# A change to a kernel

A Trainium2 kernel in Tile. Each change is traced through the code before it is run; then its result is given, and at the end why.

## The inputs

From the reference program:

~~~python
kernel_name = 'mk_prb_d1_jaxref_r4_b26716'
_drawn_inputs = setup_inputs
def setup_inputs(seed: int=0):
    np.random.seed(seed)
    _w = jnp.asarray
    def _L0_attn_setup():
        import jax, jax.numpy as jnp
        import numpy as np
        import math
        D_MODEL = 512
        NUM_HEADS = 16
        HEAD_DIM = D_MODEL // NUM_HEADS
        key = jax.random.key(seed)
        k_x, k_wqkv, k_bqkv, k_wo, k_bo = jax.random.split(key, 5)
        B, S = (2, 512)
        scale = 1.0 / math.sqrt(D_MODEL)
        return {'x': jax.random.normal(k_x, (B, S, D_MODEL), dtype=jnp.float32), 'w_qkv': jax.random.normal(k_wqkv, (3 * D_MODEL, D_MODEL), dtype=jnp.float32) * scale, 'b_qkv': jax.random.normal(k_bqkv, (3 * D_MODEL,), dtype=jnp.float32) * 0.01, 'w_out': jax.random.normal(k_wo, (D_MODEL, D_MODEL), dtype=jnp.float32) * scale, 'b_out': jax.random.normal(k_bo, (D_MODEL,), dtype=jnp.float32) * 0.01}
    _L0_attn_in = _L0_attn_setup()
    def _L0_ffn_setup():
        import jax, jax.numpy as jnp
        import numpy as np
        HIDDEN = 512
        INTER = 1408
        B, S = (2, 512)
        def _ternary(key, shape):
            return jax.random.randint(key, shape, -1, 2).astype(jnp.float32)
        key = jax.random.key(seed)
        ks = jax.random.split(key, 7)
        x = jax.random.normal(ks[0], (B, S, HIDDEN), dtype=jnp.float32)
        gate_w = _ternary(ks[1], (INTER, HIDDEN))
        up_w = _ternary(ks[2], (INTER, HIDDEN))
        down_w = _ternary(ks[3], (HIDDEN, INTER))
        gate_s = jax.random.uniform(ks[4], (INTER,), minval=0.01, maxval=0.1, dtype=jnp.float32)
        up_s = jax.random.uniform(ks[5], (INTER,), minval=0.01, maxval=0.1, dtype=jnp.float32)
        down_s = jax.random.uniform(ks[6], (HIDDEN,), minval=0.01, maxval=0.1, dtype=jnp.float32)
        return {'x': x, 'gate_w': gate_w, 'up_w': up_w, 'down_w': down_w, 'gate_s': gate_s, 'up_s': up_s, 'down_s': down_s}
    _L0_ffn_in = _L0_ffn_setup()
    _d = {'L0_attn_x': _L0_attn_in['x'], 'L0_attn_w_qkv': _L0_attn_in['w_qkv'], 'L0_attn_b_qkv': _L0_attn_in['b_qkv'], 'L0_attn_w_out': _L0_attn_in['w_out'], 'L0_attn_b_out': _L0_attn_in['b_out'], 'L0_ffn_gate_w': _L0_ffn_in['gate_w'], 'L0_ffn_up_w': _L0_ffn_in['up_w'], 'L0_ffn_down_w': _L0_ffn_in['down_w'], 'L0_ffn_gate_s': _L0_ffn_in['gate_s'], 'L0_ffn_up_s': _L0_ffn_in['up_s'], 'L0_ffn_down_s': _L0_ffn_in['down_s']}
    _x0 = _d['L0_attn_x']
    _d['L0_attn_x'] = jax.random.normal(jax.random.fold_in(jax.random.key(seed), 1), (16, 512, 512), dtype=_x0.dtype)
    del _x0
    return _d
def setup_inputs(seed=0):
    import zlib
    import numpy as np
    out = dict(_drawn_inputs(seed))
    spreads = {}
    factors = {'L0_attn_b_qkv': 8.0, 'L0_attn_b_out': 8.0}
    for name, (base, spread) in spreads.items():
        noise = np.random.default_rng([zlib.crc32(name.encode()), seed]).standard_normal(out[name].shape)
        drawn = base * np.exp(spread * noise) if base else spread * noise
        out[name] = jnp.asarray(drawn.astype(out[name].dtype))
    for name, factor in factors.items():
        out[name] = (out[name] * factor).astype(out[name].dtype)
    return out
~~~

## The kernel

This version passes the check below. Parts that the changes do not touch are left out, as marked.

~~~python
import math
from contextlib import ExitStack
import concourse.bass as bass
import concourse.tile as tile
from concourse import mybir
from concourse.masks import make_identity
from concourse._compat import with_exitstack
F16 = mybir.dt.float16
F32 = mybir.dt.float32
I32 = mybir.dt.int32
AF = mybir.ActivationFunctionType
ALU = mybir.AluOpType
AX = mybir.AxisListType
PSUM = bass.MemoryType.PSUM
NB, S, D = 16, 512, 512
H, HD = 16, 32
I = 1408
P = 128
KC = D // P
IC = I // P
NT = S // P
NG = H // 4
EPS = 1e-5
KROW = 99
def newton_rsqrt(nc, y, v, t):
    yi = y.bitcast(I32)
    nc.vector.tensor_scalar(yi, v.bitcast(I32), 1, None, ALU.logical_shift_right)
    nc.vector.tensor_scalar(yi, yi, -1, 0x5F3759DF, ALU.mult, ALU.add)
    for _ in range(3):
        nc.vector.scalar_tensor_tensor(t, v, -0.5, y, ALU.mult, ALU.mult)
        nc.vector.tensor_tensor(t, t, y, ALU.mult)
        nc.vector.scalar_tensor_tensor(y, t, 1.5, y, ALU.add, ALU.mult)
@with_exitstack
def fast_path(ctx, tc, good, x, wqkvT, bqk, bv, woT, bo, wgT, wuT, wdT, gs, us, dsc, out):
    nc = tc.nc
    pool = lambda name, **kw: ctx.enter_context(tc.tile_pool(name=name, bufs=1, **kw))
# ... lines 37 to 46 stand in the diff
    make_identity(nc, ident)
    ident16 = cp.tile([P, P], F16, name="ident16")
    nc.vector.tensor_copy(ident16, ident)
    sel = cp.tile([32, 4, P], F16, name="sel")
    sel16 = cp.tile([32, 16], F32, name="sel16")
    nc.vector.tensor_tensor(sel16, ident[0:32, 0:16], ident[0:32, 16:32], ALU.add)
    nc.vector.tensor_copy(
        sel.rearrange("p i (j d) -> p (i j) d", j=4), sel16.unsqueeze(2).to_broadcast([32, 16, 32])
    )
    mask = cp.tile([P, 512], mybir.dt.bfloat16, name="mask")
    nc.gpsimd.memset(mask, 0.0)
    nc.gpsimd.affine_select(
        mask[:, 384:512], mask[:, 384:512], [[-1, P]], ALU.is_ge, -1e30, base=0, channel_multiplier=1
    )
    bqk_c = cp.tile([P, 8], F32, name="bqk_c")
    nc.sync.dma_start(bqk_c, bqk)
    nc.vector.tensor_scalar(bqk_c[:, 0:4], bqk_c[:, 0:4], 16.0 / math.sqrt(HD), None, ALU.mult)
    nc.vector.tensor_scalar(bqk_c[:, 4:8], bqk_c[:, 4:8], 8.0, None, ALU.mult)
    bv_b = cp.tile([P, 512], F32, name="bv_b")
    nc.sync.dma_start(bv_b, bv.partition_broadcast(P))
    nc.vector.tensor_scalar(bv_b, bv_b, 32.0, None, ALU.mult)
    bo_b = cp.tile([P, 512], F32, name="bo_b")
    nc.sync.dma_start(bo_b, bo.partition_broadcast(P))
    ds_b = cp.tile([P, 512], F32, name="ds_b")
    nc.sync.dma_start(ds_b, dsc.partition_broadcast(P))
    flags = cp.tile([P, 48], F32, name="flags")
    vmin = cp.tile([P, NT], F32, name="vmin")
    nc.gpsimd.memset(vmin, 3e38)
    gsus = tmp32("gsus")
    gs_c, us_c = gsus[:, 0:IC], gsus[:, IC : 2 * IC]
    nc.sync.dma_start(gs_c, gs)
    nc.sync.dma_start(us_c, us)
    def absmax(col, src, axis=AX.X):
        nc.vector.tensor_reduce(flags[:, col : col + 1], src, axis, ALU.max, apply_absolute_value=True)
    absmax(42, bqk_c[:, 0:4])
    absmax(43, bqk_c[:, 4:8])
    absmax(44, bv_b)
    absmax(45, gs_c)
    absmax(46, us_c)
    gt_c = cp.tile([P, IC], F32, name="gt_c")
    nc.vector.tensor_scalar(gt_c, gs_c, 2.0 ** -11, None, ALU.mult)
    gu_c = cp.tile([P, IC], F32, name="gu_c")
    nc.vector.scalar_tensor_tensor(gu_c, gs_c, 2.0 ** -17, us_c, ALU.mult, ALU.mult)
    NS = 2
    QSt = [cp.tile([P, 4, 512], F16, name=f"QS{n}") for n in range(NS)]
    KSt = [cp.tile([P, 4, 512], F16, name=f"KS{n}") for n in range(NS)]
    for n in range(NS):
        nc.gpsimd.memset(KSt[n][96:99], 2.0 ** -9)
        nc.gpsimd.memset(KSt[n][96:98], 4.0)
        nc.gpsimd.memset(KSt[n][96:97], 8192.0)
    wq_h = cp.tile([P, KC, 3 * D], F16, name="wq_h")
    wq_l = cp.tile([P, KC, 3 * D], F16, name="wq_l")
    wo_h = cp.tile([P, KC, D], F16, name="wo_h")
    wo_l = cp.tile([P, KC, D], F16, name="wo_l")
    wg = cp.tile([P, KC, I], F16, name="wg")
    wu = cp.tile([P, KC, I], F16, name="wu")
    wd = cp.tile([P, IC, D], F16, name="wd")
    def load_split(src, h, l, name):
        n = src.shape[1]
        t = tmp32(name)
        nc.sync.dma_start(t[:, :n], src)
        nc.scalar.mul(h, t[:, :n], 256.0)
        nc.vector.scalar_tensor_tensor(l, t[:, :n], 256.0, h, ALU.mult, ALU.subtract)
    def load_exact(src, h, col, name):
        n = src.shape[1]
        t = tmp32(name)
        nc.sync.dma_start(t[:, :n], src)
        nc.scalar.copy(h, t[:, :n])
        nc.vector.scalar_tensor_tensor(
            t[:, :n], t[:, :n], 1.0, h, ALU.mult, ALU.not_equal, accum_out=flags[:, col : col + 1]
        )
    def load_wqkv(part):
        for kc in range(KC):
            load_split(
                wqkvT[kc * P : (kc + 1) * P, part * 512 : part * 512 + 512],
                wq_h[:, kc, part * 512 : part * 512 + 512],
                wq_l[:, kc, part * 512 : part * 512 + 512],
                f"wst_{part}_{kc}",
            )
    def load_wo():
        for kc in range(KC):
            load_split(woT[kc * P : (kc + 1) * P, :], wo_h[:, kc, :], wo_l[:, kc, :], f"wo_{kc}")
    def load_gu(c0):
        c1 = min(c0 + 512, I)
        for kc in range(KC):
            load_exact(wgT[kc * P : (kc + 1) * P, c0:c1], wg[:, kc, c0:c1], 3 * kc + c0 // 512, f"wg_{kc}_{c0}")
            load_exact(wuT[kc * P : (kc + 1) * P, c0:c1], wu[:, kc, c0:c1], 12 + 3 * kc + c0 // 512, f"wu_{kc}_{c0}")
# ... lines 134 to 191 stand in the diff
        for which in (0, 1):
            h, l = st[b].pop(("qk", g, which))
# ... lines 194 to 394 stand in the diff
        m = cp.tile([48, 1], F32, name="flag_max")
        nc.vector.tensor_reduce(m, ps[:48, :P], AX.X, ALU.max)
        ps1 = mm("flagR")
        nc.tensor.transpose(ps1[:1, :48], m, ident[:48, :48])
        lim = tmp32("limits")[:1, :144].rearrange("o (k n) -> o k n", k=3)
        lo, hi, ok = lim[:, 0, :], lim[:, 1, :], lim[:, 2, :]
        nc.gpsimd.memset(lo, -3e38)
        nc.gpsimd.memset(lo[:, 38:42], 4.0)
        nc.gpsimd.memset(lo[:, 45:47], 2.0 ** -6)
        nc.gpsimd.memset(hi, 0.0)
        nc.gpsimd.memset(hi[:, 35:38], 1.0)
        nc.gpsimd.memset(hi[:, 38:42], 256.0)
        nc.gpsimd.memset(hi[:, 42:43], 64 * 16.0 / math.sqrt(HD))
        nc.gpsimd.memset(hi[:, 43:44], 64 * 8.0)
        nc.gpsimd.memset(hi[:, 44:45], 64 * 32.0)
        nc.gpsimd.memset(hi[:, 45:47], 0.12)
        nc.gpsimd.memset(hi[:, 47:48], -(2.0 ** -40))
        nc.vector.tensor_tensor(lo, ps1[:1, :48], lo, ALU.is_ge)
        nc.vector.tensor_tensor(hi, ps1[:1, :48], hi, ALU.is_le)
        nc.vector.tensor_tensor(ok, lo, hi, ALU.mult)
# ... lines 415 to 495 stand in the diff
    pool = lambda name, n, **kw: ctx.enter_context(tc.tile_pool(name=name, bufs=n, **kw))
    cp, wk, tp = pool("g_const", 1), pool("g_work", 1), pool("g_tmp", 2)
    pp = pool("g_psum", 2, space=PSUM)
    mm = lambda name: pp.tile([P, 512], F32, tag="mm", name=name)
    ident = cp.tile([P, P], F32, name="g_ident")
    make_identity(nc, ident)
    mask = cp.tile([P, 512], F32, name="g_mask")
    nc.gpsimd.memset(mask, 0.0)
    nc.gpsimd.affine_select(
        mask[:, 384:512], mask[:, 384:512], [[-1, P]], ALU.is_ge, -3e38, base=0, channel_multiplier=1
    )
    wq_s = cp.tile([P, KC, 3 * D], F32, name="g_wq")
    wo_s = cp.tile([P, KC, D], F32, name="g_wo")
    wg_s = cp.tile([P, KC, I], F32, name="g_wg")
    wu_s = cp.tile([P, KC, I], F32, name="g_wu")
    wd_s = cp.tile([P, IC, D], F32, name="g_wd")
    for dst, src in ((wq_s, wqkvT), (wo_s, woT), (wg_s, wgT), (wu_s, wuT), (wd_s, wdT)):
        nc.sync.dma_start(dst, src.rearrange("(k p) f -> p k f", p=P))
    b_c = cp.tile([P, 8], F32, name="g_bqk")
    gs_c = cp.tile([P, IC], F32, name="g_gs")
    us_c = cp.tile([P, IC], F32, name="g_us")
    for dst, src in ((b_c, bqk), (gs_c, gs), (us_c, us)):
        nc.sync.dma_start(dst, src)
    bv_b = cp.tile([P, 512], F32, name="g_bv")
    bo_b = cp.tile([P, 512], F32, name="g_bo")
    ds_b = cp.tile([P, 512], F32, name="g_ds")
    for dst, src in ((bv_b, bv), (bo_b, bo), (ds_b, dsc)):
        nc.sync.dma_start(dst, src.partition_broadcast(P))
    with tc.For_i(0, NB, 1) as b:
        xT = wk.tile([P, KC, 512], F32, name="g_xT")
        qk = wk.tile([P, 8, 512], F32, name="g_qk")
        v = wk.tile([P, NT, 512], F32, name="g_v")
        o = wk.tile([P, KC, 512], F32, name="g_o")
        hd = wk.tile([P, IC, 512], F32, name="g_hd")
        for tb in range(NT):
            xc = tp.tile([P, 512], F32, name=f"g_x{tb}", tag="t")
            nc.sync.dma_start(xc, x[bass.ds(b, 1), tb * P : (tb + 1) * P, :].rearrange("o p f -> (o p) f"))
            bs = tp.tile([P, 6], F32, name=f"g_bs{tb}", tag="bs")
            mv = tp.tile([P, 2], F32, name=f"g_mv{tb}", tag="mv")
            r = tp.tile([P, 3], F32, name=f"g_r{tb}", tag="r")
            nc.vector.bn_stats(bs, xc)
            nc.vector.bn_aggr(mv, bs)
            nc.vector.tensor_scalar(r[:, 0:1], mv[:, 1:2], EPS, None, ALU.add)
            newton_rsqrt(nc, r[:, 1:2], r[:, 0:1], r[:, 2:3])
            nc.vector.tensor_scalar(xc, xc, mv[:, 0:1], r[:, 1:2], ALU.subtract, ALU.mult)
            ps = mm(f"g_tr{tb}")
            for kc in range(KC):
                nc.tensor.transpose(ps[:, kc * P : (kc + 1) * P], xc[:, kc * P : (kc + 1) * P], ident)
            nc.scalar.copy(
                xT[:, :, tb * P : (tb + 1) * P], ps.rearrange("p (k n) -> p k n", k=KC)
            )
        for c in range(8):
            ps = mm(f"g_qk{c}")
            for kc in range(KC):
                nc.tensor.matmul(
                    ps, wq_s[:, kc, c * P : (c + 1) * P], xT[:, kc, :], start=(kc == 0), stop=(kc == KC - 1)
                )
            nc.scalar.activation(qk[:, c, :], ps, AF.Identity, bias=b_c[:, c : c + 1])
        for tb in range(NT):
            ps = mm(f"g_v{tb}")
            for kc in range(KC):
                nc.tensor.matmul(
                    ps,
                    xT[:, kc, tb * P : (tb + 1) * P],
                    wq_s[:, kc, 2 * D : 3 * D],
                    start=(kc == 0),
                    stop=(kc == KC - 1),
                )
            nc.vector.tensor_tensor(v[:, tb, :], ps, bv_b, ALU.add)
        for c in range(KC):
            av = pp.tile([P, 512], F32, tag="av", name=f"g_av{c}")
            for j in range(4):
                rows = slice(32 * j, 32 * j + 32)
                for i in range(NT):
                    n = (i + 1) * P
                    tag = f"{c}_{j}_{i}"
                    ps = mm(f"g_s{tag}")
# ... lines 573 to 580 left out
                    sc = tp.tile([P, 512], F32, tag="t", name=f"g_sc{tag}")
                    m = tp.tile([P, 2], F32, tag="m", name=f"g_m{tag}")
                    nc.vector.scalar_tensor_tensor(
                        sc[:, :n], ps[:, :n], 1.0 / math.sqrt(HD), mask[:, 512 - n :], ALU.mult, ALU.add
# ... lines 585 to 608 left out
        for ic in range(IC):
            pss = []
# ... lines 611 to 623 left out
        for tb in range(NT):
# ... lines 625 to 632 left out
            xr = tp.tile([P, 512], F32, tag="pT", name=f"g_xr{tb}")
# ... lines 634 to 650 left out
def kernel(**inputs):
# ... lines 652 to 677 left out
    for (name, v) in feeds:
        v = np.ascontiguousarray(v)
        arrays["in_" + name] = v
        aps.append(nc.dram_tensor("in_" + name, v.shape, mybir.dt.from_np(v.dtype), kind="ExternalInput").ap())
    o = nc.dram_tensor("out_0", (NB, S, D), F32, kind="ExternalOutput").ap()
    with tile.TileContext(nc, schedule_with_timeline_sim=True) as tc:
        _program(tc, dict(zip((n for n, _ in feeds), aps)), o)
    r = run_bass_kernel_spmd(nc, [arrays], core_ids=[0])
    return r.results[0]["out_0"]
~~~

## The check

Each version is built for the chip and then run in the instruction-level simulator with its race detector on. The run must end, and the outputs must be finite and agree with the reference within bounds. A version can fail by a data race, a semaphore race, a deadlock, NaN or inf, wrong values, a read of memory that it has not written, or a refusal by the build. The simulator fills memory that was never written with NaN and refuses most reads of bytes that still belong to an earlier tile. Tile gives a tile its slot at its first write; tiles of one tag take their slots in the order in which the code first writes them, while other ready work may be reordered; a deadlock over slots is found when the kernel is built. The race detector takes semaphore waits and drains, with what follows from them, as order. Queue order serves between TensorE's matmuls and transposes, except in the row-tile case below; on another engine it does not order a compute instruction's write after an earlier compute instruction's read, whatever the distance. It also counts as data races, when nothing orders them, two engines on one PSUM bank and 32-partition quadrant, reads included; two matmuls from different row tiles of one tiling mode into one bank and quadrant; and two Pool instructions in which different Q7 cores both read or both write the same 16 partitions, the cores being counted from each operand's start partition. A wait on an engine's compute instruction covers its earlier compute instructions. Most reads of SBUF or PSUM bytes last written under another tensor's name are refused, padding included.

## Change 1, to the kernel above

~~~diff
--- before.py
+++ after.py
@@ -37,10 +37,10 @@
     cp = pool("const")
     wk = pool("work")
     pp = pool("psum", space=PSUM)
-    def tmp32(name):
-        return wk.tile([P, 512], F32, tag="tmp32", name=name, bufs=8)
+    def tmp32(name, tag="tmp32", bufs=4):
+        return wk.tile([P, 512], F32, tag=tag, name=name, bufs=bufs)
     def tmp16(name):
-        return wk.tile([P, 512], F16, tag="tmp16", name=name, bufs=5)
+        return wk.tile([P, 512], F16, tag="tmp16", name=name, bufs=4)
     def mm(name, dt=F32):
         return pp.tile([P, 512], dt, tag="mm", name=name, bufs=3)
     ident = cp.tile([P, P], F32, name="ident")
@@ -134,58 +134,105 @@
     def load_wd():
         for ic in range(IC):
             load_exact(wdT[ic * P : (ic + 1) * P, :], wd[:, ic, :], 24 + ic, f"wd_{ic}")
-    st = {}
-    def ln_stats(b):
-        xs = []
-        mv = wk.tile([P, NT, 2], F32, tag="mv", name=f"mv_{b}", bufs=2)
-        bs = wk.tile([P, NT, 6], F32, tag="bs", name=f"bs_{b}", bufs=1)
+    events = []
+    def at(when, fn, *a):
+        events.append((when, len(events), fn, a))
+    class Fill:
+        def __init__(self):
+            self.items, self.total = [], 0.0
+        def pe(self, dur, fn, *a):
+            self.items.append((dur, fn, a))
+            self.total += dur
+        def after(self, lag, fn, *a):
+            self.items.append((None, fn, a, lag))
+        def place(self, t0, length):
+            t, k = t0, length / max(self.total, 1e-9)
+            for it in self.items:
+                if it[0] is None:
+                    at(t + it[3], it[1], *it[2])
+                else:
+                    at(t, it[1], *it[2])
+                    t += it[0] * k
+    def mm_group(f, ps, ops, piece=4):
+        n = len(ops)
+        def run(k0, k1):
+            for k in range(k0, k1):
+                l, r = ops[k]()
+                nc.tensor.matmul(ps(), l, r, start=(k == 0), stop=(k == n - 1))
+        for k0 in range(0, n, piece):
+            k1 = min(k0 + piece, n)
+            f.pe(0.2135 * (k1 - k0), run, k0, k1)
+    class Lazy:
+        def __init__(self, make):
+            self.make, self.t = make, None
+        def __call__(self):
+            if self.t is None:
+                self.t = self.make()
+            return self.t
+    st = [dict() for _ in range(NB)]
+    grp = {}
+    def ln_load(b):
+        s = st[b]
+        s["xs"] = []
         for tb in range(NT):
             xc = wk.tile([P, 512], F32, tag="xc", name=f"xc_{b}_{tb}", bufs=4)
             nc.sync.dma_start(xc, x[b, tb * P : (tb + 1) * P, :])
-            nc.vector.bn_stats(bs[:, tb, :], xc)
-            nc.vector.bn_aggr(mv[:, tb, :], bs[:, tb, :])
-            xs.append(xc)
-        sm = lambda n, dt=F32: wk.tile([P, NT], dt, tag="ln_" + n, name=f"ln_{n}_{b}", bufs=2)
-        v, y, t = sm("v"), sm("y"), sm("t")
-        nc.vector.tensor_scalar(v, mv[:, :, 1], EPS, 2.0 ** -20, ALU.add, ALU.mult)
-        nc.vector.tensor_tensor(vmin, vmin, mv[:, :, 1], ALU.min)
+            s["xs"].append(xc)
+        s["mv"] = wk.tile([P, NT, 2], F32, tag="mv", name=f"mv_{b}", bufs=2)
+        s["bs"] = wk.tile([P, NT, 6], F32, tag="bs", name=f"bs_{b}", bufs=1)
+    def ln_stat(b, tb):
+        s = st[b]
+        nc.vector.bn_stats(s["bs"][:, tb, :], s["xs"][tb])
+        nc.vector.bn_aggr(s["mv"][:, tb, :], s["bs"][:, tb, :])
+    def ln_rstd(b):
+        s = st[b]
+        v, y, t = (wk.tile([P, NT], F32, tag="ln_" + n, name=f"ln_{n}_{b}", bufs=1) for n in "vyt")
+        nc.vector.tensor_scalar(v, s["mv"][:, :, 1], EPS, 2.0 ** -20, ALU.add, ALU.mult)
+        nc.vector.tensor_tensor(vmin, vmin, s["mv"][:, :, 1], ALU.min)
         newton_rsqrt(nc, y, v, t)
-        for tb in range(NT):
-            nc.vector.tensor_scalar(
-                xs[tb], xs[tb], mv[:, tb, 0:1], y[:, tb : tb + 1], ALU.subtract, ALU.mult
-            )
-        st[b] = dict(xs=xs)
-        st[b]["xh"] = wk.tile([P, KC, 512], F16, tag="xh", name=f"xh_{b}", bufs=2)
-        st[b]["xl"] = wk.tile([P, KC, 512], F16, tag="xl", name=f"xl_{b}", bufs=2)
-    def ln_tr(b, kc):
-        s = st[b]
-        ps = mm(f"lnT_{b}_{kc}")
-        for tb in range(NT):
-            nc.tensor.transpose(
-                ps[:, tb * P : (tb + 1) * P], s["xs"][tb][:, kc * P : (kc + 1) * P], ident
-            )
-        nc.scalar.copy(s["xh"][:, kc, :], ps)
-        nc.vector.tensor_tensor(s["xl"][:, kc, :], ps, s["xh"][:, kc, :], ALU.subtract)
-    def qk_proj(b, g, which):
+        s["rstd"] = y
+    def ln_norm(b, tb):
+        s = st[b]
+        xc = s["xs"][tb]
+        nc.vector.tensor_scalar(
+            xc, xc, s["mv"][:, tb, 0:1], s["rstd"][:, tb : tb + 1], ALU.subtract, ALU.mult
+        )
+    def ln_tr(f, b, kc):
+        s = st[b]
+        ps = Lazy(lambda: mm(f"lnT_{b}_{kc}"))
+        def tr():
+            if kc == 0:
+                s["xh"] = wk.tile([P, KC, 512], F16, tag="xh", name=f"xh_{b}", bufs=2)
+                s["xl"] = wk.tile([P, KC, 512], F16, tag="xl", name=f"xl_{b}", bufs=2)
+            for tb in range(NT):
+                nc.tensor.transpose(
+                    ps()[:, tb * P : (tb + 1) * P], s["xs"][tb][:, kc * P : (kc + 1) * P], ident
+                )
+        f.pe(0.45, tr)
+        f.after(0.3, lambda: nc.scalar.copy(s["xh"][:, kc, :], ps()))
+        f.after(1.0, lambda: nc.vector.tensor_tensor(s["xl"][:, kc, :], ps(), s["xh"][:, kc, :], ALU.subtract))
+    def qk_proj(f, b, g, which):
         s = st[b]
         off = which * 512 + g * P
-        ps = mm(f"qk_{b}_{g}_{which}")
-        n = 0
-        for w, xx in ((wq_h, "xh"), (wq_h, "xl"), (wq_l, "xh")):
-            for kc in range(KC):
-                nc.tensor.matmul(
-                    ps, w[:, kc, off : off + P], s[xx][:, kc, :], start=(n == 0), stop=(n == 11)
-                )
-                n += 1
-        t = tmp32(f"qkt_{b}_{g}_{which}")
+        nm = f"{b}_{g}_{which}"
+        ps = Lazy(lambda: mm("qk_" + nm))
+        t = Lazy(lambda: tmp32("qkt_" + nm))
+        h = Lazy(lambda: tmp16("qkh_" + nm))
+        l = Lazy(lambda: tmp16("qkl_" + nm))
+        mm_group(
+            f,
+            ps,
+            [
+                (lambda w=w, xx=xx, kc=kc: (w[:, kc, off : off + P], s[xx][:, kc, :]))
+                for w, xx in ((wq_h, "xh"), (wq_h, "xl"), (wq_l, "xh"))
+                for kc in range(KC)
+            ],
+        )
         sc = 2.0 ** -14 / math.sqrt(HD) if which == 0 else 2.0 ** -15
-        nc.scalar.activation(
-            t, ps, AF.Identity, bias=bqk_c[:, 4 * which + g : 4 * which + g + 1], scale=sc
-        )
-        h = tmp16(f"qkh_{b}_{g}_{which}")
-        l = tmp16(f"qkl_{b}_{g}_{which}")
-        nc.vector.tensor_copy(h, t)
-        nc.gpsimd.tensor_tensor(l, t, h, ALU.subtract)
+        bias = bqk_c[:, 4 * which + g : 4 * which + g + 1]
+        f.after(0.3, lambda: nc.scalar.activation(t(), ps(), AF.Identity, bias=bias, scale=sc))
+        f.after(1.2, lambda: nc.vector.tensor_copy(h(), t()))
+        f.after(1.8, lambda: nc.gpsimd.tensor_tensor(l(), t(), h(), ALU.subtract))
         s[("qk", g, which)] = (h, l)
     def qk_place(b, g):
         slot = (b * NG + g) % NS
@@ -194,201 +241,242 @@
             dst = (QSt if which == 0 else KSt)[slot]
             order = (h, h, l) if which == 0 else (h, l, h)
             for r, src in enumerate(order):
-                nc.sync.dma_start(dst[32 * r : 32 * r + 32], src)
-    def v_proj(b, tb):
-        s = st[b]
+                nc.sync.dma_start(dst[32 * r : 32 * r + 32], src())
+    def v_proj(f, b, tb):
+        s = st[b]
+        ps = Lazy(lambda: mm(f"v_{b}_{tb}"))
+        t = Lazy(lambda: tmp32(f"vt_{b}_{tb}"))
         if tb == 0:
-            s["vh"] = wk.tile([P, NT, 512], F16, tag="vh", name=f"vh_{b}", bufs=2)
-            s["vl"] = wk.tile([P, NT, 512], F16, tag="vl", name=f"vl_{b}", bufs=2)
-        ps = mm(f"v_{b}_{tb}")
-        n = 0
-        for xx, w in (("xh", wq_h), ("xh", wq_l), ("xl", wq_h)):
-            for kc in range(KC):
-                nc.tensor.matmul(
-                    ps,
-                    s[xx][:, kc, tb * P : (tb + 1) * P],
-                    w[:, kc, 1024:1536],
-                    start=(n == 0),
-                    stop=(n == 11),
-                )
-                n += 1
-        t = tmp32(f"vt_{b}_{tb}")
-        nc.vector.scalar_tensor_tensor(t, ps, 2.0 ** -13, bv_b, ALU.mult, ALU.add)
-        nc.vector.tensor_copy(s["vh"][:, tb, :], t)
-        nc.gpsimd.tensor_tensor(s["vl"][:, tb, :], t, s["vh"][:, tb, :], ALU.subtract)
-    sm_ = {}
-    def s1_step(b, g, j, i):
-        key = (b, g)
+            s["vh"] = Lazy(lambda: wk.tile([P, NT, 512], F16, tag="vh", name=f"vh_{b}", bufs=2))
+            s["vl"] = Lazy(lambda: wk.tile([P, NT, 512], F16, tag="vl", name=f"vl_{b}", bufs=2))
+        mm_group(
+            f,
+            ps,
+            [
+                (lambda w=w, xx=xx, kc=kc: (s[xx][:, kc, tb * P : (tb + 1) * P], w[:, kc, 1024:1536]))
+                for xx, w in (("xh", wq_h), ("xh", wq_l), ("xl", wq_h))
+                for kc in range(KC)
+            ],
+        )
+        def cast():
+            nc.vector.scalar_tensor_tensor(t(), ps(), 2.0 ** -13, bv_b, ALU.mult, ALU.add)
+            nc.vector.tensor_copy(s["vh"]()[:, tb, :], t())
+        f.after(0.3, cast)
+        f.after(
+            1.5, lambda: nc.gpsimd.tensor_tensor(s["vl"]()[:, tb, :], t(), s["vh"]()[:, tb, :], ALU.subtract)
+        )
+    def s1_step(when, b, g, j, i):
         slot = (b * NG + g) % NS
-        if key not in sm_:
-            sm_[key] = dict(
-                negm=wk.tile([P, 16], F32, tag="negm", name=f"negm_{b}_{g}", bufs=2),
-                den=wk.tile([P, 16], F32, tag="den", name=f"den_{b}_{g}", bufs=2),
-            )
         c = j * 4 + i
         n = (i + 1) * P
-        ps = pp.tile([P, 512], F32, tag="s1", name=f"s1_{b}_{g}_{j}_{i}", bufs=2)
-        nc.tensor.matmul(
-            ps[:, :n],
-            QSt[slot][0:96, j, i * P : (i + 1) * P],
-            KSt[slot][0:96, j, 0:n],
-            start=True,
-            stop=True,
-        )
-        negm, den = sm_[key]["negm"], sm_[key]["den"]
-        nc.vector.tensor_tensor_reduce(
-            ps[:, :n], ps[:, :n], mask[:, 512 - n :], -(2.0 ** -7), 3e38, ALU.add, ALU.min, negm[:, c : c + 1]
-        )
-        nc.scalar.activation(
-            ps[:, :n], ps[:, :n], AF.Exp, bias=negm[:, c : c + 1], scale=-1.0, accum_out=den[:, c : c + 1]
-        )
-    def s1_fin(b, g):
-        slot = (b * NG + g) % NS
-        d = sm_[(b, g)]
-        negm, den = d["negm"], d["den"]
-        pc = wk.tile([P, 80], F16, tag="pc", name=f"pc_{b}_{g}", bufs=2)
-        r1 = wk.tile([P, 16], F32, tag="r1", name=f"r1_{b}_{g}", bufs=1)
-        r2 = wk.tile([P, 16], F32, tag="r2", name=f"r2_{b}_{g}", bufs=1)
-        nc.vector.tensor_scalar(pc[:, 32:48], negm, 2.0 ** -6, None, ALU.mult)
-        nc.vector.scalar_tensor_tensor(r1, pc[:, 32:48], -64.0, negm, ALU.mult, ALU.add)
-        nc.vector.tensor_scalar(pc[:, 48:64], r1, 32.0, None, ALU.mult)
-        nc.vector.scalar_tensor_tensor(r2, pc[:, 48:64], -(2.0 ** -5), r1, ALU.mult, ALU.add)
-        nc.vector.tensor_scalar(pc[:, 64:80], r2, 2.0 ** 16, None, ALU.mult)
-        rd = wk.tile([P, 16], F32, tag="rd", name=f"rd_{b}_{g}", bufs=1)
-        nc.vector.reciprocal(
-            rd.rearrange("p (i j) -> p j i", i=4), den.rearrange("p (j i) -> p j i", i=4)
-        )
-        nc.vector.tensor_scalar(pc[:, 0:16], rd, 512.0, None, ALU.mult)
-        nc.vector.scalar_tensor_tensor(pc[:, 16:32], rd, 512.0, pc[:, 0:16], ALU.mult, ALU.subtract)
-        ps = mm(f"mT_{b}_{g}", F16)
-        nc.tensor.transpose(ps[:80, :P], pc, ident16)
-        mT = wk.tile([80, P], F16, tag="mT", name=f"mTs_{b}_{g}", bufs=2)
-        nc.vector.tensor_copy(mT, ps[:80, :P])
-        nc.sync.dma_start(QSt[slot][96:99].rearrange("p j (i c) -> p (j i) c", i=4), mT[32:80])
-        d["rT"] = mT[0:32]
-    def s2_step(b, g, kb, js):
-        d = sm_[(b, g)]
-        slot = (b * NG + g) % NS
-        n = S - kb * P
-        w = n * len(js)
-        ps = pp.tile([P, 512], F32, tag="s2", name=f"s2_{b}_{g}_{kb}_{js[0]}", bufs=2)
-        for u, j in enumerate(js):
+        ps = Lazy(lambda: pp.tile([P, 512], F32, tag="s1", name=f"s1_{b}_{g}_{j}_{i}", bufs=2))
+        d = grp[(b, g)]
+        def score():
             nc.tensor.matmul(
-                ps[:, u * n : (u + 1) * n],
-                KSt[slot][0:KROW, j, kb * P : (kb + 1) * P],
-                QSt[slot][0:KROW, j, kb * P : 512],
+                ps()[:, :n],
+                QSt[slot][0:96, j, i * P : (i + 1) * P],
+                KSt[slot][0:96, j, 0:n],
                 start=True,
                 stop=True,
             )
-        p32 = tmp32(f"p_{b}_{g}_{kb}_{js[0]}")
-        nc.scalar.activation(p32[:, :w], ps[:, :w], AF.Exp, scale=2.0 ** -7)
-        dg = p32[:, :w].rearrange("p (u n) -> p u n", n=n)[:, :, 0:P]
-        nc.gpsimd.affine_select(
-            dg, dg, [[0, len(js)], [1, P]], ALU.is_ge, 0.0, base=0, channel_multiplier=-1
-        )
-        ph = wk.tile([P, 512], F16, tag="ph", name=f"ph_{b}_{g}_{kb}_{js[0]}", bufs=7)
-        pl = wk.tile([P, 512], F16, tag="pl", name=f"pl_{b}_{g}_{kb}_{js[0]}", bufs=7)
-        nc.scalar.mul(ph[:, :w], p32[:, :w], 2.0 ** 15)
-        nc.vector.scalar_tensor_tensor(pl[:, :w], p32[:, :w], 2.0 ** 15, ph[:, :w], ALU.mult, ALU.subtract)
+        def rowmax():
+            nc.vector.tensor_tensor_reduce(
+                ps()[:, :n], ps()[:, :n], mask[:, 512 - n :], -(2.0 ** -7), 3e38, ALU.add, ALU.min,
+                d["negm"]()[:, c : c + 1],
+            )
+        def rowsum():
+            nc.scalar.activation(
+                ps()[:, :n], ps()[:, :n], AF.Exp, bias=d["negm"]()[:, c : c + 1], scale=-1.0,
+                accum_out=d["den"]()[:, c : c + 1],
+            )
+        at(when, score)
+        at(when + 0.35, rowmax)
+        at(when + 0.55 + 0.15 + 0.001 * n, rowsum)
+    def s1_fin(when, b, g):
+        slot = (b * NG + g) % NS
+        d = grp[(b, g)]
+        nm = f"{b}_{g}"
+        pc = Lazy(lambda: wk.tile([P, 80], F16, tag="pc", name="pc_" + nm, bufs=1))
+        ps = Lazy(lambda: pp.tile([P, 512], F16, tag="s2", name="mT_" + nm, bufs=2))
+        mT = Lazy(lambda: wk.tile([80, P], F16, tag="mT", name="mTs_" + nm, bufs=2))
+        def pieces():
+            p, negm, den = pc(), d["negm"](), d["den"]()
+            r1 = wk.tile([P, 16], F32, tag="r1", name="r1_" + nm, bufs=1)
+            r2 = wk.tile([P, 16], F32, tag="r2", name="r2_" + nm, bufs=1)
+            rd = wk.tile([P, 16], F32, tag="rd", name="rd_" + nm, bufs=1)
+            nc.vector.tensor_scalar(p[:, 32:48], negm, 2.0 ** -6, None, ALU.mult)
+            nc.vector.scalar_tensor_tensor(r1, p[:, 32:48], -64.0, negm, ALU.mult, ALU.add)
+            nc.vector.tensor_scalar(p[:, 48:64], r1, 32.0, None, ALU.mult)
+            nc.vector.scalar_tensor_tensor(r2, p[:, 48:64], -(2.0 ** -5), r1, ALU.mult, ALU.add)
+            nc.vector.tensor_scalar(p[:, 64:80], r2, 2.0 ** 16, None, ALU.mult)
+            nc.vector.reciprocal(
+                rd.rearrange("p (i j) -> p j i", i=4), den.rearrange("p (j i) -> p j i", i=4)
+            )
+            nc.vector.tensor_scalar(p[:, 0:16], rd, 512.0, None, ALU.mult)
+            nc.vector.scalar_tensor_tensor(p[:, 16:32], rd, 512.0, p[:, 0:16], ALU.mult, ALU.subtract)
+        def place():
+            nc.vector.tensor_copy(mT(), ps()[:80, :P])
+            nc.sync.dma_start(QSt[slot][96:99].rearrange("p j (i c) -> p (j i) c", i=4), mT()[32:80])
+            d["rT"] = mT()[0:32]
+        at(when, pieces)
+        at(when + 1.2, lambda: nc.tensor.transpose(ps()[:80, :P], pc(), ident16))
+        at(when + 1.5, place)
+    def s2_step(when, b, g, kb, js):
+        d = grp[(b, g)]
+        slot = (b * NG + g) % NS
+        nm = f"{b}_{g}_{kb}_{js[0]}"
+        n = S - kb * P
+        w = n * len(js)
+        ps = Lazy(lambda: pp.tile([P, 512], F32, tag="s2", name="s2_" + nm, bufs=2))
+        p32 = Lazy(lambda: tmp32("p_" + nm, "p32", 3))
+        ph = Lazy(lambda: wk.tile([P, 512], F16, tag="ph", name="ph_" + nm, bufs=7))
+        pl = Lazy(lambda: wk.tile([P, 512], F16, tag="pl", name="pl_" + nm, bufs=7))
+        def score():
+            for u, j in enumerate(js):
+                nc.tensor.matmul(
+                    ps()[:, u * n : (u + 1) * n],
+                    KSt[slot][0:KROW, j, kb * P : (kb + 1) * P],
+                    QSt[slot][0:KROW, j, kb * P : 512],
+                    start=True,
+                    stop=True,
+                )
+        def causal():
+            dg = p32()[:, :w].rearrange("p (u n) -> p u n", n=n)[:, :, 0:P]
+            nc.gpsimd.affine_select(
+                dg, dg, [[0, len(js)], [1, P]], ALU.is_ge, 0.0, base=0, channel_multiplier=-1
+            )
+        at(when, score)
+        at(when + 0.35, lambda: nc.scalar.activation(p32()[:, :w], ps()[:, :w], AF.Exp, scale=2.0 ** -7))
+        at(when + 0.95, causal)
+        at(when + 1.5, lambda: nc.scalar.mul(ph()[:, :w], p32()[:, :w], 2.0 ** 15))
+        at(
+            when + 2.1,
+            lambda: nc.vector.scalar_tensor_tensor(
+                pl()[:, :w], p32()[:, :w], 2.0 ** 15, ph()[:, :w], ALU.mult, ALU.subtract
+            ),
+        )
         for u, j in enumerate(js):
-            d[("p", kb, j)] = (ph[:, u * n : (u + 1) * n], pl[:, u * n : (u + 1) * n])
-    def av_step(b, g, kb):
-        d = sm_[(b, g)]
-        s = st[b]
-        if kb == 0:
-            d["av"] = pp.tile([P, 512], F32, tag="av", name=f"av_{b}_{g}", bufs=1)
-        av = d["av"]
-        for ps_i, (vn, pi) in enumerate((("vh", 0), ("vl", 0), ("vh", 1))):
+            d[("p", kb, j)] = tuple(
+                (lambda z=z, u=u: z()[:, u * n : (u + 1) * n]) for z in (ph, pl)
+            )
+    def av_step(when, b, g, kb):
+        d = grp[(b, g)]
+        def run(ps_i, vn, pi):
             for j in range(4):
                 f = g * P + j * 32
                 nc.tensor.matmul(
-                    av[j * 32 : (j + 1) * 32, kb * P : 512],
-                    s[vn][:, kb, f : f + 32],
-                    d[("p", kb, j)][pi],
+                    d["av"]()[j * 32 : (j + 1) * 32, kb * P : 512],
+                    st[b][vn]()[:, kb, f : f + 32],
+                    d[("p", kb, j)][pi](),
                     start=(kb == 0 and ps_i == 0),
                     stop=(kb == 3 and ps_i == 2),
                     skip_group_check=True,
                 )
-    def av_fin(b, g):
-        d = sm_.pop((b, g))
-        s = st[b]
-        R = mm(f"R_{b}_{g}")
-        for i in range(4):
-            nc.tensor.matmul(R[:, i * P : (i + 1) * P], sel[:, i, :], d["rT"], start=True, stop=True)
-        r = tmp32(f"Rs_{b}_{g}")
-        nc.scalar.copy(r, R)
-        nc.vector.scalar_tensor_tensor(r, d["av"], 2.0 ** -24, r, ALU.mult, ALU.mult)
-        oh = wk.tile([P, 512], F16, tag="oh", name=f"oh_{b}_{g}", bufs=4)
-        ol = wk.tile([P, 512], F16, tag="ol", name=f"ol_{b}_{g}", bufs=4)
-        nc.scalar.copy(oh, r)
-        nc.gpsimd.tensor_tensor(ol, r, oh, ALU.subtract)
-        s.setdefault("o", []).append((oh, ol))
-    def ffn_chunk(b, ic):
-        s = st[b]
-        pss = []
-        for w, nm in ((wg, "g"), (wu, "u")):
-            ps = mm(f"{nm}_{b}_{ic}")
-            n = 0
-            for kc in range(KC):
-                for xx in ("xh", "xl"):
-                    nc.tensor.matmul(
-                        ps, w[:, kc, ic * P : (ic + 1) * P], s[xx][:, kc, :], start=(n == 0), stop=(n == 7)
-                    )
-                    n += 1
-            pss.append(ps)
-        t = tmp32(f"ft_{b}_{ic}")
-        nc.scalar.activation(t, pss[0], AF.Tanh, scale=gt_c[:, ic : ic + 1])
-        nc.vector.scalar_tensor_tensor(t, t, 1.0, pss[0], ALU.add, ALU.mult)
-        nc.vector.scalar_tensor_tensor(t, pss[1], gu_c[:, ic : ic + 1], t, ALU.mult, ALU.mult)
-        hh = wk.tile([P, 512], F16, tag="hh", name=f"hh_{b}_{ic}", bufs=11)
-        hl = wk.tile([P, 512], F16, tag="hl", name=f"hl_{b}_{ic}", bufs=11)
-        nc.scalar.copy(hh, t)
-        nc.gpsimd.tensor_tensor(hl, t, hh, ALU.subtract)
-        s.setdefault("hd", []).append((hh, hl))
-    def down_tile(b, tb):
-        s = st[b]
-        ps = mm(f"dn_{b}_{tb}")
-        n = 0
-        for ic in range(IC):
-            for u in range(2):
-                nc.tensor.matmul(
-                    ps, s["hd"][ic][u][:, tb * P : (tb + 1) * P], wd[:, ic, :], start=(n == 0), stop=(n == 2 * IC - 1)
-                )
-                n += 1
-        xr = wk.tile([P, 512], F32, tag="xr", name=f"xr_{b}_{tb}", bufs=1)
-        nc.sync.dma_start(xr, x[b, tb * P : (tb + 1) * P, :])
-        nc.gpsimd.tensor_tensor(xr, xr, bo_b, ALU.add)
-        y = wk.tile([P, 512], F32, tag="y", name=f"y_{b}_{tb}", bufs=4)
-        nc.vector.scalar_tensor_tensor(y, ps, 2.0 ** -4, ds_b, ALU.mult, ALU.mult)
-        nc.gpsimd.tensor_tensor(y, y, xr, ALU.add)
-        s.setdefault("y", []).append(y)
-    def out_tile(b, tb):
-        s = st[b]
-        ps = mm(f"op_{b}_{tb}")
-        n = 0
-        for g in range(NG):
-            oh, ol = s["o"][g]
-            for o, w in ((oh, wo_h), (oh, wo_l), (ol, wo_h)):
-                nc.tensor.matmul(ps, o[:, tb * P : (tb + 1) * P], w[:, g, :], start=(n == 0), stop=(n == 11))
-                n += 1
-        y = s["y"][tb]
-        nc.vector.scalar_tensor_tensor(y, ps, 2.0 ** -13, y, ALU.mult, ALU.add)
-        nc.sync.dma_start(out[b, tb * P : (tb + 1) * P, :], y)
-        if tb == NT - 1:
-            st.pop(b)
-    def merge(a, f):
-        ev = [((k + 0.5) / len(a), 0, fn) for k, fn in enumerate(a)]
-        ev += [((k + 0.5) / len(f), 1, fn) for k, fn in enumerate(f)]
-        for _, _, fn in sorted(ev, key=lambda e: (e[0], e[1])):
-            fn()
+        for ps_i, (vn, pi) in enumerate((("vh", 0), ("vl", 0), ("vh", 1))):
+            at(when + 0.3 * ps_i, run, ps_i, vn, pi)
+    def av_fin(when, b, g):
+        d = grp[(b, g)]
+        nm = f"{b}_{g}"
+        R = Lazy(lambda: pp.tile([P, 512], F32, tag="s2", name="R_" + nm, bufs=2))
+        r = Lazy(lambda: tmp32("Rs_" + nm, "r32", 1))
+        oh = Lazy(lambda: wk.tile([P, 512], F16, tag="oh", name="oh_" + nm, bufs=5))
+        ol = Lazy(lambda: wk.tile([P, 512], F16, tag="ol", name="ol_" + nm, bufs=5))
+        def spread():
+            for i in range(4):
+                nc.tensor.matmul(R()[:, i * P : (i + 1) * P], sel[:, i, :], d["rT"], start=True, stop=True)
+        at(when - 1.3, spread)
+        at(when - 0.9, lambda: nc.scalar.copy(r(), R()))
+        at(
+            when + 0.3,
+            lambda: nc.vector.scalar_tensor_tensor(r(), d["av"](), 2.0 ** -24, r(), ALU.mult, ALU.mult),
+        )
+        at(when + 1.2, lambda: nc.scalar.copy(oh(), r()))
+        at(when + 1.9, lambda: nc.gpsimd.tensor_tensor(ol(), r(), oh(), ALU.subtract))
+        st[b][("o", g)] = (oh, ol)
+    def ffn_chunk(f, b, ic):
+        s = st[b]
+        nm = f"{b}_{ic}"
+        pg = Lazy(lambda: mm("g_" + nm))
+        pu = Lazy(lambda: mm("u_" + nm))
+        t = Lazy(lambda: tmp32("ft_" + nm))
+        hh = Lazy(lambda: wk.tile([P, 512], F16, tag="hh", name="hh_" + nm, bufs=11))
+        hl = Lazy(lambda: wk.tile([P, 512], F16, tag="hl", name="hl_" + nm, bufs=11))
+        s[("hd", ic)] = (hh, hl)
+        ops = lambda w: [
+            (lambda xx=xx, kc=kc: (w[:, kc, ic * P : (ic + 1) * P], s[xx][:, kc, :]))
+            for kc in range(KC)
+            for xx in ("xh", "xl")
+        ]
+        mm_group(f, pg, ops(wg))
+        f.after(0.3, lambda: nc.scalar.activation(t(), pg(), AF.Tanh, scale=gt_c[:, ic : ic + 1]))
+        f.after(1.1, lambda: nc.vector.scalar_tensor_tensor(t(), t(), 1.0, pg(), ALU.add, ALU.mult))
+        mm_group(f, pu, ops(wu))
+        f.after(
+            0.3,
+            lambda: nc.vector.scalar_tensor_tensor(t(), pu(), gu_c[:, ic : ic + 1], t(), ALU.mult, ALU.mult),
+        )
+        f.after(1.2, lambda: nc.scalar.copy(hh(), t()))
+        f.after(2.0, lambda: nc.gpsimd.tensor_tensor(hl(), t(), hh(), ALU.subtract))
+    def down_tile(f, b, tb):
+        s = st[b]
+        ps = Lazy(lambda: mm(f"dn_{b}_{tb}"))
+        xr = Lazy(lambda: wk.tile([P, 512], F32, tag="xr", name=f"xr_{b}_{tb}", bufs=1))
+        y = Lazy(lambda: wk.tile([P, 512], F32, tag="y", name=f"y_{b}_{tb}", bufs=4))
+        s[("y", tb)] = y
+        f.after(0.0, lambda: nc.sync.dma_start(xr(), x[b, tb * P : (tb + 1) * P, :]))
+        f.after(2.5, lambda: nc.gpsimd.tensor_tensor(xr(), xr(), bo_b, ALU.add))
+        mm_group(
+            f,
+            ps,
+            [
+                (lambda ic=ic, u=u: (s[("hd", ic)][u]()[:, tb * P : (tb + 1) * P], wd[:, ic, :]))
+                for ic in range(IC)
+                for u in range(2)
+            ],
+        )
+        f.after(
+            0.3, lambda: nc.vector.scalar_tensor_tensor(y(), ps(), 2.0 ** -4, ds_b, ALU.mult, ALU.mult)
+        )
+        f.after(1.1, lambda: nc.gpsimd.tensor_tensor(y(), y(), xr(), ALU.add))
+    def out_tile(f, b, tb):
+        s = st[b]
+        ps = Lazy(lambda: mm(f"op_{b}_{tb}"))
+        mm_group(
+            f,
+            ps,
+            [
+                (lambda g=g, u=u, w=w: (s[("o", g)][u]()[:, tb * P : (tb + 1) * P], w[:, g, :]))
+                for g in range(NG)
+                for u, w in ((0, wo_h), (0, wo_l), (1, wo_h))
+            ],
+        )
+        f.after(
+            0.3,
+            lambda: nc.vector.scalar_tensor_tensor(
+                s[("y", tb)](), ps(), 2.0 ** -13, s[("y", tb)](), ALU.mult, ALU.add
+            ),
+        )
+        f.after(1.2, lambda: nc.sync.dma_start(out[b, tb * P : (tb + 1) * P, :], s[("y", tb)]()))
+    ranges = cp.tile([P, 44], F32, name="ranges")
+    rng_src = [(wq_h, kc, 512 * k) for k in range(3) for kc in range(KC)]
+    rng_src += [(wo_h, kc, 0) for kc in range(KC)]
+    rng_cols = {38: (0, 4), 39: (4, 8), 40: (8, 12), 41: (12, 16)}
+    for col, w in ((35, wg), (36, wu), (37, wd)):
+        k0 = len(rng_src)
+        if w is wd:
+            rng_src += [(w, ic, 0) for ic in range(IC)]
+        else:
+            rng_src += [(w, kc, c0) for kc in range(KC) for c0 in (0, 704)]
+        rng_cols[col] = (k0, len(rng_src))
     def weight_range(k):
-        if k < 3:
-            absmax(38 + k, wq_h[:, :, 512 * k : 512 * k + 512], AX.XY)
-        elif k == 3:
-            absmax(41, wo_h, AX.XY)
-        else:
-            absmax(31 + k, (wg, wu, wd)[k - 4], AX.XY)
+        w, a, c0 = rng_src[k]
+        n = 704 if (w is wg or w is wu) else 512
+        nc.vector.tensor_reduce(
+            ranges[:, k : k + 1], w[:, a, c0 : c0 + n], AX.X, ALU.max, apply_absolute_value=True
+        )
     def count_good():
+        for col, (k0, k1) in rng_cols.items():
+            nc.vector.tensor_reduce(flags[:, col : col + 1], ranges[:, k0:k1], AX.X, ALU.max)
         nc.vector.tensor_reduce(flags[:, 47:48], vmin, AX.X, ALU.min, negate=True)
         ps = mm("flagT")
         nc.tensor.transpose(ps[:48, :P], flags, ident)
@@ -415,81 +503,109 @@
         nc.vector.tensor_reduce(lo[:, 0:1], ok, AX.X, ALU.add)
         nc.vector.tensor_copy(good, lo[:, 0:1])
     NSLOT = NB * NG
-    L = lambda fn, *a: (lambda: fn(*a))
-    def s1_list(s):
-        b, g = divmod(s, NG)
-        r = [L(s1_step, b, g, j, i) for j in range(4) for i in range(4)]
-        return r + [L(s1_fin, b, g)]
-    def s2_list(s):
-        b, g = divmod(s, NG)
-        r = []
-        for kb in range(4):
-            per = (1, 1, 2, 4)[kb]
-            r += [L(s2_step, b, g, kb, tuple(range(j, j + per))) for j in range(0, 4, per)]
-            if kb:
-                r.append(L(av_step, b, g, kb - 1))
-        return r + [L(av_step, b, g, 3), L(av_fin, b, g)]
-    def qk_list(s):
-        b, g = divmod(s, NG)
-        return [L(qk_proj, b, g, 0), L(qk_proj, b, g, 1)]
-    def fillers(s):
-        b, g = divmod(s, NG)
-        r = []
-        if s + 2 < NSLOT:
-            r += qk_list(s + 2)
-        if g == 0:
-            if b > 0:
-                r += [L(out_tile, b - 1, tb) for tb in range(NT)]
-            if b + 1 < NB:
-                r.append(L(ln_stats, b + 1))
-        r += [L(ffn_chunk, b, ic) for ic in ((0, 1, 2), (3, 4, 5, 6, 7), (8, 9, 10), ())[g]]
-        if b + 1 < NB:
-            if g == 1:
-                r += [L(ln_tr, b + 1, kc) for kc in range(KC)]
-            if g == 2:
-                r += [L(v_proj, b + 1, tb) for tb in (0, 1)]
-            if g == 3:
-                r += [L(v_proj, b + 1, tb) for tb in (2, 3)]
-        r += [L(down_tile, b, tb) for tb in ((), (), (0,), (1, 2, 3))[g]]
-        if 4 <= s < 11:
-            r.append(L(weight_range, s - 4))
-        if s == NSLOT - 2:
-            r.append(count_good)
-        return r
-    ln_stats(0)
+    start = 0.0
     load_wqkv(0)
     load_wqkv(1)
+    def attention_slot(s, t0, T):
+        if s + 1 < NSLOT:
+            b, g = divmod(s + 1, NG)
+            grp[(b, g)] = dict(
+                negm=Lazy(lambda: wk.tile([P, 16], F32, tag="negm", name=f"negm_{b}_{g}", bufs=2)),
+                den=Lazy(lambda: wk.tile([P, 16], F32, tag="den", name=f"den_{b}_{g}", bufs=2)),
+                av=Lazy(lambda: pp.tile([P, 512], F32, tag="av", name=f"av_{b}_{g}", bufs=1)),
+            )
+            for k in range(16):
+                s1_step(t0 + T * 0.84 * k / 16, b, g, k // 4, k % 4)
+            s1_fin(t0 + T * 0.84 + 1.2, b, g)
+        if s >= 0:
+            b, g = divmod(s, NG)
+            t = t0 + 2.0
+            dt = T * 0.80 / 11
+            for kb in range(4):
+                per = (1, 1, 2, 4)[kb]
+                for j in range(0, 4, per):
+                    s2_step(t, b, g, kb, tuple(range(j, j + per)))
+                    t += dt
+                av_step(t - dt + 3.4, b, g, kb)
+            av_fin(t - dt + 4.7, b, g)
+            if s + 2 < NSLOT:
+                at(t - dt + 0.6, qk_place, *divmod(s + 2, NG))
+    def fillers(s):
+        f = Fill()
+        b, g = divmod(s, NG)
+        if s + 2 < NSLOT:
+            for which in (0, 1):
+                qk_proj(f, *divmod(s + 2, NG), which)
+        if g == 1 and b > 0:
+            for tb in range(NT):
+                out_tile(f, b - 1, tb)
+        if g == 1 and b + 1 < NB:
+            for kc in range(KC):
+                ln_tr(f, b + 1, kc)
+        for ic in (range(6), range(6, 8), range(8, IC), ())[g]:
+            ffn_chunk(f, b, ic)
+        if g == 2 and b + 1 < NB:
+            for tb in range(NT):
+                v_proj(f, b + 1, tb)
+        if g == 3:
+            for tb in range(NT):
+                down_tile(f, b, tb)
+        return f
+    ln_load(0)
+    for tb in range(NT):
+        ln_stat(0, tb)
+    ln_rstd(0)
+    for tb in range(NT):
+        ln_norm(0, tb)
+    f = Fill()
     for kc in range(KC):
-        ln_tr(0, kc)
-    load_wqkv(2)
+        ln_tr(f, 0, kc)
+    f.pe(1.5, lambda: None)
     for s in (0, 1):
-        for fn in qk_list(s):
-            fn()
-        qk_place(0, s)
-    for c0 in (0, 512, 1024):
-        load_gu(c0)
+        for which in (0, 1):
+            qk_proj(f, 0, s, which)
+        f.after(3.5, qk_place, 0, s)
+    f.place(-30.0, 14.0)
+    at(-25.0, load_wqkv, 2)
+    f = Fill()
     for tb in range(NT):
-        v_proj(0, tb)
-    load_wd()
-    load_wo()
-    for fn in s1_list(0):
-        fn()
+        v_proj(f, 0, tb)
+    f.place(-16.0, 15.0)
+    for k, c0 in enumerate((0, 512, 1024)):
+        at(-15.9 + 4 * k, load_gu, c0)
+    at(0.0, load_wd)
+    at(5.0, load_wo)
+    attention_slot(-1, -16.0, 16.0)
+    events.sort(key=lambda e: e[:2])
+    for _, _, fn, a in events:
+        fn(*a)
+    del events[:]
     for s in range(NSLOT):
-        a1 = s2_list(s)
-        a2 = s1_list(s + 1) if s + 1 < NSLOT else []
-        att = []
-        n = max(len(a1), len(a2))
-        i1 = i2 = 0
-        for k in range(n):
-            while i2 < len(a2) * (k + 1) / n:
-                att.append(a2[i2]); i2 += 1
-            while i1 < len(a1) * (k + 1) / n:
-                att.append(a1[i1]); i1 += 1
-        merge(att, fillers(s))
-        if s + 2 < NSLOT:
-            qk_place(*divmod(s + 2, NG))
+        b, g = divmod(s, NG)
+        f = fillers(s)
+        T = f.total + 7.4
+        attention_slot(s, start, T)
+        f.place(start, T)
+        if g == 0 and b + 1 < NB:
+            at(start, ln_load, b + 1)
+            for tb in range(NT):
+                at(start + 8 + 4 * tb, ln_stat, b + 1, tb)
+            at(start + 24, ln_rstd, b + 1)
+            for tb in range(NT):
+                at(start + 26 + 2 * tb, ln_norm, b + 1, tb)
+        if s >= 8 and s - 8 < len(rng_src):
+            at(start + 0.5 * T, weight_range, s - 8)
+        if s == NSLOT - 2:
+            at(start, count_good)
+        start += T
+    f = Fill()
     for tb in range(NT):
-        out_tile(NB - 1, tb)
+        out_tile(f, NB - 1, tb)
+    f.place(start + 3.0, 12.0)
+    events.sort(key=lambda e: e[:2])
+    with tc.manual_schedule(engines={mybir.EngineType.PE}):
+        for _, _, fn, a in events:
+            fn(*a)
 @with_exitstack
 def general_path(ctx, tc, x, wqkvT, bqk, bv, woT, bo, wgT, wuT, wdT, gs, us, dsc, out):
     nc = tc.nc
~~~

### Trace

1. Hunks, in order.
 - Hunk 1: `tmp32` takes tag and bufs (4 by default), and `tmp16` goes from 5 to 4.
 - Hunk 2: `events`/`at`, `Fill`, `mm_group`, `Lazy`. The LN stages are split, `qk_proj` becomes lazy, and the `ln_*` tags drop to bufs=1.
 - Hunk 3: every stage emits timed events. `p32` has 3 bufs, `r32` 1, `oh`/`ol` 5, `pc` 1. The transposed pieces and `R` move from PSUM tag `mm` to `s2`. `ranges` is new, and `count_good` reduces it.
 - Hunk 4: slot timing, warm-up, main loop, sorted emission, and `manual_schedule` for PE.

2. PSUM: `mm` 3 + `s1` 2 + `s2` 2 + `av` 1 = 8 banks, which is all of them. The F16 `mT_` tile pads to one bank.

3. SBUF is near its limit, so the bytes per partition are summed with 32-byte rounding.
 - Constants: ident 512, ident16 256, sel 1024, sel16 64, mask 1024, bqk_c 32, three biases 6144, flags 192, vmin 32, gt/gu 128, QS/KS 16384, wq 24576, wo 8192, wg/wu 22528, wd 11264, ranges 192, flag_max 32. Sum 92576.
 - Work: tmp32+p32+r32 16384, tmp16 4096, xc 8192, xh/xl 16384, vh/vl 16384, ph/pl 14336, oh/ol 10240, hh/hl 22528, xr 2048, y 8192, mT 512, pc 160, negm/den 256, r1/r2/rd 192, mv 64, bs 96, ln 96. Sum 120160.
 - Total 212736, against about 208 KiB (about 212,800). It fits by under 100 bytes. A small `good` tile made outside still fits; the Trainium skill's SBUF page gives that limit only as approximate.

4. Slot lengths. Fill totals: g0 5.124+6·3.416 = 25.62, T = 33.02. g1 T = 31.40 (21.16 for b=0). g2 T = 33.02 (17.65 for b=15). g3 T = 31.31 (26.19 for b=15). `place` stretches the PE items by T/total; lags are not stretched.

5. Does s1 finish before its consumers? The last `score` is at 0.7875T and its `rowsum` 1.212 later. `pieces` is at 0.84T+1.2, later by 0.0525T−0.012 > 0. The DMA into QS rows 96:99 is at 0.84T+2.7; at T=17.65 that is 17.52, inside the slot. The next slot's s2 starts at +2. Tag `s1`: tile k+2 starts 0.105T later, at least 1.68, against a life of at most 1.212. It closes.

6. s2 and av. dt = 0.0727T, with steps m=0..10. p32 lives 1.75 and its third successor comes at 3dt ≥ 3.85. ph tile 7 is first written at t7+1.5, while av kb 0 last reads at t3+4.0; 4dt ≥ 5.1 keeps the order. `pl` at t+2.1 precedes av at t+3.4. The av result is read at t_last+5.0, after the last run at t_last+4.0. The next `av` tile (bufs=1) starts in the next slot at 2+3dt+3.4, while the worst spill, after T=17.65, reads at 2+12.83+5.0−17.65 = 2.18. It closes.

7. Tag `s2` with three users: each tile lives under 0.4. `mT_` starts at 0.84T+2.4 and `R` at 0.727T+5.4. They can coincide near T=26.5, but then only those two are live, since s2 steps have ended. `mT` has bufs=2, and its rT is read one slot later. It closes.

8. qk: `qk_place` for s+2 comes at t_last+0.6, after the last s2 score of s on the same QS/KS slot, and long after `l` (about 10 at the latest). tmp16 holds exactly four per slot, released by those DMAs before the next slot's h. In warm-up, slot 0 is placed at −17.8 and its s1 starts at −16; slot 1's place comes at −12.5, while its h begins 3.85 after slot 0's end against a place at 3.5. Good.

9. LN and x: g0 loads at 0, stats at 8..20, rstd 24, norms 26..32, T=33.02. `ln_tr` is in g1; `xh` of b+1 is first read in g2. The `xh` slot it takes was last used by batch b−1's FFN. The written-before-read order holds.

10. FFN and down at b=15, g2: the last `hl` lands at +2.0 in slot 63, where down starts at 0. Does tile 0 read chunk 10 too early? Its piece with ops 20, 21 runs at 20·0.2135·1.394 = 5.95. It does not. oh/ol: the sixth tile, for (b+1,1), is written near 30.7 in g1, after out's reads end near 20. Five bufs suffice. The final out starts at +3, and the last `ol` is at +1.45.

11. `mm` with PE order fixed. ffn: pg is released 1.1 after its group, and the fourth tile comes later. `ln_tr` at k=1.308: the fourth tile starts at 1.766, release at 1.589. Warm-up is different: k=14/13.548, fourth tile at 1.395, the subtract of the first at 1.465. So the fourth transpose is emitted before that last read. That part is outside `manual_schedule`, and the subtract depends only on earlier work, so the stalled transpose does not block it.

12. `xr` has the same inversion: the next tile's `dma_start(xr(), ...)` is emitted at group end, while the previous `y` add that releases xr comes 1.1 later. Only PE is held manually; the add does not depend on the new load, so it stays ready and the load waits. No cycle. PE's own next group writes `mm` and does not need xr.

13. `count_good` at the start of s=62: live `mm` are the last pu, the new pg, then flagT; flagR needs a slot. flagT is released by the reduce into `m`, which depends on nothing later on PE. `ranges` has 43 entries, finished at s=50. `vmin` is final since s=56. Columns 38..41 and 35..37 receive the same maxima as before.

14. Late binding: `negm`, `den` and `av` lambdas in `attention_slot` use b, g, which `b, g = divmod(s, NG)` then rebinds. Does it mix data? The grp key is evaluated at once, and only the name string is late. Names are shifted by one slot, so slot 0 and slot 1 both yield `negm_0_0`. Two tiles of one tag sharing a name remain separate objects; names may default to the variable in loops, so repeats are normal. Other lambdas bind loop variables by default or sit in per-call scopes.

15. Operands: PSUM is touched only by PE, Vector and Scalar; the Pool ops use SBUF (`affine_select` on p32, subtracts). av keeps start only at kb 0, pass 0 per quadrant, and runs as one bank owner. Interleaved groups sit in separate banks or, within `av`, in separate quadrants, so a start clears no other sum.

16. Weighing: no value is read before its producer in emission order, and no PE instruction needs a slot whose release lies behind a later PE instruction. The riskiest accesses are the bufs=1 `av` (closed by the read at t_last+5.0) and the SBUF margin of under 100 bytes. Residual risks are a build refusal over space or repeated names, and a slot deadlock at `xr`. Forecast: the version passes.

Verdict before the run: it passes the check (chance of passing: 77 in 100).

### Result

The version passed the check.

## Why change 1 passed

A near version read memory that it had not written, or went out of bounds:

~~~text
RuntimeError: Attempt to read data for sbuf tensor xh_0_198 (id: 50) accessed memory that's uninitialized
~~~

From that version to this one:

~~~diff
--- before.py
+++ after.py
@@ -540,13 +540,12 @@
             for tb in range(NT):
                 out_tile(f, b - 1, tb)
+        if g == 1 and b + 1 < NB:
+            for kc in range(KC):
+                ln_tr(f, b + 1, kc)
         for ic in (range(6), range(6, 8), range(8, IC), ())[g]:
             ffn_chunk(f, b, ic)
-        if b + 1 < NB:
-            if g == 1:
-                for kc in range(KC):
-                    ln_tr(f, b + 1, kc)
-            if g == 2:
-                for tb in range(NT):
-                    v_proj(f, b + 1, tb)
+        if g == 2 and b + 1 < NB:
+            for tb in range(NT):
+                v_proj(f, b + 1, tb)
         if g == 3:
             for tb in range(NT):
@@ -562,4 +561,5 @@
     for kc in range(KC):
         ln_tr(f, 0, kc)
+    f.pe(1.5, lambda: None)
     for s in (0, 1):
         for which in (0, 1):
@@ -604,5 +604,5 @@
     f.place(start + 3.0, 12.0)
     events.sort(key=lambda e: e[:2])
-    with tc.manual_schedule():
+    with tc.manual_schedule(engines={mybir.EngineType.PE}):
         for _, _, fn, a in events:
             fn(*a)
~~~

The easiest break is the warm-up hand-off from `ln_tr(f, 0, kc)` to the first `qk_proj`. Emission order decides what counts as written, and `f.after` lags are not stretched or counted in `total`. The part on the lags is printed in `Fill`.

The first piece of `qk_proj` reads `xh` for kc 0 to 3 at once. Without `f.pe(1.5, lambda: None)` the total is 1.8 + 10.248 = 12.048 and the stretch 1.162. The fourth transpose's time then ends at −27.91, where the first piece is emitted, while its `nc.scalar.copy(s["xh"][:, kc, :], ps())` comes 0.3 later, at −27.61. The kc 3 part of `xh` is therefore read unwritten. The message names `xh_0_198`, batch 0's tile, which fits; kc 3 is likely, as the message gives no offset.

With the line, the stretch is 1.0334: the copy is at −27.84 and the first piece at −26.59.

The `manual_schedule` line opens only after the warm-up events have been emitted, so it does not touch this read. The reordering hunk keeps the same rule for later batches. With `ln_tr` last in g = 1, the next slot's `qk_proj` for batch b+1 would be emitted at `start`, 0.3 before the last copy. Now `ffn_chunk` calls stand between them. That later-batch fault by itself was not run.

On a chip. No chip run of this version is shown, and a pass in the simulator leaves that open.

The trace in hindsight. Step 16 decided it with "no value is read before its producer in emission order". That is true, but no step worked out the warm-up read of `xh`, where the near version failed. Step 9 covered the later batches, and steps 8 and 11 visited the warm-up only for `tmp16`, placement and `mm` slots.

Step 4, "g1 T = 31.40 (21.16 for b=0)", omits b=15: no `ln_tr` there, so 22.204 + 7.4 = 29.60. Step 7, "each tile lives under 0.4", is false for `R`: −1.3 to −0.9 is 0.4. Neither changes the order.

The space sum, 212736, recounts correctly. The pass settles for this build the doubts over space, repeated names and the `xr` slot.

To carry over. When a change emits instructions by computed times, compare each producer's lagged time with its first reader's at every stage hand-off, warm-up included, because a lag that is not counted in the stage length lets the next stage be emitted first.
